# A change to a kernel

A Trainium2 kernel in Tile for eight cores. Each change is traced through the code before it is run; then its result is given, and at the end why.

## The inputs

From the reference program:

~~~python
kernel_name = 'mk_seq_preln_d1_jaxref_r8_046dd5'
~~~

The reference program's inputs, by name, type and shape, before any split over the cores:

~~~text
L0_attn_hidden_states: bfloat16 [8, 512, 256]
L0_attn_q_w: bfloat16 [2048, 256]
L0_attn_q_b: bfloat16 [2048]
L0_attn_k_w: bfloat16 [2048, 256]
L0_attn_k_b: bfloat16 [2048]
L0_attn_v_w: bfloat16 [2048, 256]
L0_attn_v_b: bfloat16 [2048]
L0_attn_a_w: bfloat16 [16, 256]
L0_attn_a_b: bfloat16 [16]
L0_attn_b_w: bfloat16 [16, 256]
L0_attn_b_b: bfloat16 [16]
L0_attn_og_w: bfloat16 [2048, 256]
L0_attn_o_w: bfloat16 [256, 2048]
L0_attn_o_b: bfloat16 [256]
L0_ffn_w_fc: bfloat16 [640, 256]
L0_ffn_w_proj: bfloat16 [256, 640]
~~~

## The kernel

This version passes the check below.

~~~python
import concourse.bass as bass
import concourse.tile as tile
from concourse import mybir
from concourse.masks import make_identity
F32 = mybir.dt.float32
BF16 = mybir.dt.bfloat16
AF = mybir.ActivationFunctionType
ALU = mybir.AluOpType
NH, D, H, L = 16, 128, 256, 512
NT = L // 128
HF = 640
NF = HF // 128
BLOCKS = [(0, 2), (2, 2)]
NB = len(BLOCKS)
LN_EPS = 1e-5
NORM_EPS2 = float(D) * 1e-24
def input_shard_spec():
    return {"L0_attn_hidden_states": (("core_a", "core_b", "hbm"), None, None)}
def kernel(tc, ins, outs):
    nc = tc.nc
    x_d = ins["L0_attn_hidden_states"][0]
    out_d = outs[0]
    import contextlib
    with contextlib.ExitStack() as es:
        cst = es.enter_context(tc.sbuf_pool(name="cst", bufs=1))
        wk = es.enter_context(tc.sbuf_pool(name="wk", bufs=4))
        ps = es.enter_context(tc.psum_pool(name="ps", bufs=4))
        dr = es.enter_context(tc.tile_pool(name="dr", bufs=1, space=bass.MemoryType.DRAM))
        def mm(shape, dtype=F32, name="mm"):
            return ps.tile(shape, dtype, tag="mm", name=name)
        def opb(c, shape, name="op"):
            return ps.tile(shape, F32, tag=f"op{c}", name=name, bufs=1)
        ET = mybir.EngineType
        es.enter_context(tc.manual_schedule(engines={ET.PE, ET.Activation, ET.DVE, ET.Pool, ET.SP}))
        xt = cst.tile([128, NT, H], BF16, name="xt")
        xv = x_d.rearrange("(t p) f -> p t f", p=128)
        nc.sync.dma_start(out=xt[:, 0:2, :], in_=xv[:, 0:2, :])
        nc.scalar.dma_start(out=xt[:, 2:4, :], in_=xv[:, 2:4, :])
        qkb_row = cst.tile([32, D], BF16, name="qkb_row")
        nc.scalar.dma_start(out=qkb_row[0:16, :], in_=ins["L0_attn_q_b"][:].rearrange("(h d) -> h d", d=D))
        nc.scalar.dma_start(out=qkb_row[16:32, :], in_=ins["L0_attn_k_b"][:].rearrange("(h d) -> h d", d=D))
        wT = {}
        for nm in ("q", "k", "v", "og"):
            wT[nm] = cst.tile([128, 2, NH * D], BF16, name=f"w{nm}T")
        bwT = cst.tile([128, 2, NH], BF16, name="bwT")
        owT = cst.tile([128, NH, H], BF16, name="owT")
        fcT = cst.tile([128, 2, HF], BF16, name="fcT")
        pjT = cst.tile([128, NF, H], BF16, name="pjT")
        vb = cst.tile([128, NH * D], BF16, name="vb")
        ob = cst.tile([128, H], BF16, name="ob")
        bb = cst.tile([128, NH], BF16, name="bb")
        def wload(nm, g):
            sl = slice(g * 512, (g + 1) * 512)
            nc.sync.dma_start_transpose(out=wT[nm][:, :, sl], in_=ins[f"L0_attn_{nm}_w"][sl, :])
        def wrest(nm):
            dst, src = {"ow": (owT, "L0_attn_o_w"), "fc": (fcT, "L0_ffn_w_fc"), "pj": (pjT, "L0_ffn_w_proj"),
                        "bw": (bwT, "L0_attn_b_w")}[nm]
            nc.sync.dma_start_transpose(out=dst[:], in_=ins[src][:, :])
        wload("q", 0)
        wload("k", 0)
        wrest("bw")
        nc.sync.dma_start(out=bb[:], in_=ins["L0_attn_b_b"][:].partition_broadcast(128))
        for g in range(1, 4):
            wload("q", g)
            wload("k", g)
        wload("v", 0)
        wload("og", 0)
        nc.sync.dma_start(out=vb[:], in_=ins["L0_attn_v_b"][:].partition_broadcast(128))
        nc.sync.dma_start(out=ob[:], in_=ins["L0_attn_o_b"][:].partition_broadcast(128))
        wrest("fc")
        wrest("pj")
        wrest("ow")
        late = [lambda: (wload("og", 1), wload("v", 1)), lambda: (wload("og", 2), wload("v", 2)),
                lambda: (wload("og", 3), wload("v", 3)), lambda: None]
        wz = cst.tile([128, 512], BF16, name="wz")
        nc.vector.memset(wz[:], 0.0)
        eps_t = cst.tile([128, 1], F32, name="eps_t")
        nc.vector.memset(eps_t[:], LN_EPS)
        ones_c = cst.tile([128, 1], BF16, name="ones_c")
        nc.vector.memset(ones_c[:], 1.0)
        ones_b = cst.tile([128, 128], BF16, name="ones_b")
        nc.vector.memset(ones_b[:], 1.0)
        dummy = cst.tile([128, 1], F32, name="dummy")
        nc.scalar.activation(dummy[:], eps_t[:], AF.Sqrt)
        ident = cst.tile([128, 128], BF16, name="ident")
        make_identity(nc, ident[:])
        mask = cst.tile([128, 64], BF16, name="mask")
        nc.gpsimd.memset(mask[:], 1.0)
        for c in range(2):
            half = mask[c * 64:(c + 1) * 64, :]
            nc.gpsimd.affine_select(out=half, in_=half, compare_op=ALU.is_ge, fill=0.0, base=0,
                                    pattern=[[1, 64]], channel_multiplier=-1)
        def warm(n, cols=512):
            wps = mm([128, 512], name="warm")
            for _ in range(n):
                nc.tensor.matmul(wps[:, 0:cols], lhsT=wz[:, 0:128], rhs=wz[:, 0:cols], start=True, stop=True)
        warm(10)
        I32 = mybir.dt.int32
        def rsqrt_steps(eng, w, y, n, nm):
            ti = wk.tile([128, n], I32, name=f"nt{nm}", bufs=2)
            a = wk.tile([128, n], F32, name=f"na{nm}", bufs=2)
            eng.tensor_scalar(ti[:], w.bitcast(I32), 1, None, ALU.arith_shift_right)
            yield
            eng.tensor_scalar(y.bitcast(I32), ti[:], -1.0, 1597463007.0, ALU.mult, ALU.add)
            yield
            for _ in range(2):
                eng.tensor_tensor(a[:], y, y, ALU.mult)
                yield
                eng.scalar_tensor_tensor(a[:], a[:], -0.5, w, ALU.mult, ALU.mult)
                yield
                eng.scalar_tensor_tensor(y, a[:], 1.5, y, ALU.add, ALU.mult)
                yield
        def normalize(eng, dst, src, mean, rs):
            if eng == "act":
                nb = wk.tile([128, 1], F32, name="nb")
                nc.vector.scalar_tensor_tensor(nb[:], mean, -1.0, rs, ALU.mult, ALU.mult)
                nc.scalar.activation(dst, src, AF.Identity, scale=rs, bias=nb[:])
            else:
                eng.tensor_scalar(dst, src, mean, rs, ALU.subtract, ALU.mult)
        hsT = cst.tile([128, 2, L], BF16, name="hsT")
        mv1 = cst.tile([128, NT, 2], F32, name="mv1")
        rs1 = cst.tile([128, NT], F32, name="rs1")
        def stats(t):
            st = wk.tile([128, 6], F32, name="st1")
            nc.vector.bn_stats(out=st[:], in_=xt[:, t, :])
            nc.vector.bn_aggr(out=mv1[:, t, :], in_=st[:])
        def std(half):
            hl = slice(2 * half, 2 * half + 2)
            nc.scalar.activation(rs1[:, hl], mv1[:, hl, 1], AF.Sqrt, bias=eps_t[:])
        def rstd(half):
            hl = slice(2 * half, 2 * half + 2)
            nc.vector.reciprocal(rs1[:, hl], rs1[:, hl])
        def norm_T(t, eng, copy):
            hs = wk.tile([128, H], BF16, name="hs1")
            normalize(eng, hs[:], xt[:, t, :], mv1[:, t, 0:1], rs1[:, t:t + 1])
            tp = mm([128, 2, 128], BF16, name="tp1")
            for kb in range(2):
                nc.tensor.transpose(tp[:, kb, :], hs[:, kb * 128:(kb + 1) * 128], ident[:])
            if t < 3:
                warm(1, 256)
            copy(hsT[:, :, t * 128:(t + 1) * 128], tp[:])
        stats(0)
        stats(1)
        std(0)
        stats(2)
        rstd(0)
        norm_T(0, nc.vector, nc.scalar.copy)
        stats(3)
        std(1)
        norm_T(1, "act", nc.scalar.copy)
        rstd(1)
        norm_T(2, nc.vector, nc.scalar.copy)
        norm_T(3, nc.vector, nc.vector.tensor_copy)
        bps = mm([128, 32], BF16, name="bps")
        nc.tensor.transpose(bps[:], qkb_row[:], ident[0:32, 0:32])
        qkb = cst.tile([128, 32], F32, name="qkb")
        nc.vector.tensor_copy(qkb[:], bps[:])
        side = []
        def pull(n):
            for _ in range(n):
                for one in list(side):
                    if one[1]:
                        one[1] -= 1
                        continue
                    try:
                        one[1] = next(one[0]) or 0
                        break
                    except StopIteration:
                        side.remove(one)
        def add(gen, rank=1):
            side.append([gen, 0, rank])
            side.sort(key=lambda one: one[2])
        qT = cst.tile([128, NH, L], BF16, name="qT")
        kT = cst.tile([128, NH, L], BF16, name="kT")
        ssq = {}
        rn = cst.tile([128, 4, 2, 4, NT], F32, name="rn")
        rqd = dr.tile([64, 128], BF16, name="rqd")
        rqbc = cst.tile([128, NH, L], BF16, name="rqbc")
        sqs = {}
        K_ON_DVE = (0, 1, 2, 3, 5, 8, 11, 14)
        Q_SQ_DVE = (4, 7, 9, 12, 15)
        def qk_proj(h):
            for j, (nm, dst) in enumerate(zip("qk", (qT, kT))):
                p = (opb(j, [128, L], name="qk") if h % 3 == 2 else mm([128, L], name="qk"))[:]
                for kb in range(2):
                    nc.tensor.matmul(p, lhsT=wT[nm][:, kb, h * D:(h + 1) * D], rhs=hsT[:, kb, :],
                                     start=kb == 0, stop=kb == 1)
                bias = qkb[:, j * 16 + h:j * 16 + h + 1]
                if j == 1 and h in K_ON_DVE:
                    nc.vector.tensor_scalar(dst[:, h, :], p, bias, None, ALU.add)
                    pull(1)
                else:
                    nc.scalar.activation(dst[:, h, :], p, AF.Identity, bias=bias)
        def qk_sq(h):
            for j in (1, 0):
                dst = (qT, kT)[j]
                sq = wk.tile([128, L], BF16, name=f"sq{j}")
                eng = nc.gpsimd if j == 0 and h not in Q_SQ_DVE else nc.vector
                eng.tensor_tensor(sq[:], dst[:, h, :], dst[:, h, :], ALU.mult)
                if eng is nc.vector:
                    pull(1)
                sqs[h, j] = sq
        def qk_sums(h):
            if h % 4 == 0:
                ssq[h // 4] = ps.tile([128, 2, 4, NT], F32, name="ssq", tag="y", bufs=2)
            for j in (1, 0):
                sq = sqs.pop((h, j))
                for t in range(NT):
                    nc.tensor.matmul(ssq[h // 4][:, j, h % 4, t:t + 1], lhsT=sq[:, t * 128:(t + 1) * 128],
                                     rhs=ones_c[:], start=True, stop=True)
        bz = cst.tile([128, NT, NH], F32, name="bz")
        beta = cst.tile([128, NH, NT], F32, name="beta")
        rkb = cst.tile([128, NH, NT], F32, name="rkb")
        def norm_begin(g):
            w = wk.tile([128, 32], F32, name="nw", bufs=2)
            nc.vector.tensor_scalar(w[:], ssq[g][:].rearrange("p a h t -> p (a h t)"), NORM_EPS2, None,
                                    ALU.max)
            return w
        def norm_steps(g, w):
            y = rn[:, g, :, :, :].rearrange("p a h t -> p (a h t)")
            yield from rsqrt_steps(nc.vector, w[:], y, 32, "n")
            rqb = wk.tile([128, 16], BF16, name="rqb", bufs=2)
            nc.vector.tensor_copy(rqb[:], rn[:, g, 0, :, :].rearrange("p h t -> p (h t)"))
            nc.vector.tensor_tensor(rkb[:, g * 4:(g + 1) * 4, :], rn[:, g, 1, :, :],
                                    beta[:, g * 4:(g + 1) * 4, :], ALU.mult)
            yield 2
            rqp = mm([16, 128], BF16, name="rqp")
            nc.tensor.transpose(rqp[:], rqb[:], ident[:])
            yield 2
            rqs = wk.tile([16, 128], BF16, name="rqs", bufs=2)
            nc.vector.tensor_copy(rqs[:], rqp[:])
            nc.sync.dma_start(out=rqd[g * 16:(g + 1) * 16, :], in_=rqs[:])
            src = rqd[g * 16:(g + 1) * 16, :].rearrange("a b -> (a b)")
            nc.sync.dma_start(out=rqbc[:, g * 4:(g + 1) * 4, :].rearrange("p h l -> p (h l)"),
                              in_=src.partition_broadcast(128))
            late.pop(0)()
            yield
        def beta_logits():
            bp = mm([128, NT, NH], name="bp")
            for t in range(NT):
                for kb in range(2):
                    nc.tensor.matmul(bp[:, t, :], lhsT=hsT[:, kb, t * 128:(t + 1) * 128], rhs=bwT[:, kb, :],
                                     start=kb == 0, stop=kb == 1)
            nc.vector.tensor_tensor(bz[:], bp[:], bb[:].unsqueeze(1).to_broadcast([128, NT, NH]), ALU.add)
        def betas():
            nc.scalar.activation(beta[:].rearrange("p h t -> p t h"), bz[:], AF.Softplus)
        tern = {}
        fsc = cst.tile([128, 1], F32, name="fsc")
        def tern_steps(w, nm):
            wf = w[:].rearrange("p a b -> p (a b)")
            n = wf.shape[1]
            C = n // 5
            lo = cst.tile([128, n], BF16, name=f"lo{nm}")
            I16 = mybir.dt.int16
            nc.vector.tensor_scalar(lo[:].bitcast(I16), wf.bitcast(I16), 0x7FFF, None, ALU.bitwise_and)
            yield 3
            p = mm([128, C], name=f"abp{nm}")
            for c in range(5):
                nc.tensor.matmul(p[:], lhsT=ones_b[:], rhs=lo[:, c * C:(c + 1) * C], start=c == 0, stop=c == 4)
            s = cst.tile([128, 1], F32, name=f"abs{nm}")
            junk = wk.tile([128, C], F32, name="junk", bufs=2)
            nc.scalar.activation(junk[:], p[:], AF.Copy, accum_out=s[:])
            yield 3
            m = cst.tile([128, 1], F32, name=f"mean{nm}")
            nc.vector.tensor_scalar(m[:], s[:], 1.0 / (n * 128), 1e-5, ALU.mult, ALU.max)
            yield
            th = cst.tile([128, 2], F32, name=f"th{nm}")
            nc.vector.tensor_scalar(th[:, 0:1], m[:], 0.7, None, ALU.mult)
            nc.vector.tensor_scalar(th[:, 1:2], m[:], -0.7, None, ALU.mult)
            yield
            nc.vector.tensor_scalar(lo[:], wf, th[:, 1:2], None, ALU.is_lt)
            yield
            nc.vector.tensor_scalar(wf, wf, th[:, 0:1], None, ALU.is_gt)
            yield
            for c in range(5):
                cs = slice(c * C, (c + 1) * C)
                nc.gpsimd.tensor_tensor(wf[:, cs], wf[:, cs], lo[:, cs], ALU.subtract)
                yield
            tern[nm] = m
        def tern_all():
            yield from tern_steps(fcT, "fc")
            yield from tern_steps(pjT, "pj")
            nc.vector.tensor_tensor(fsc[:], tern["fc"][:], tern["fc"][:], ALU.mult)
            nc.vector.tensor_tensor(fsc[:], fsc[:], tern["pj"][:], ALU.mult)
            yield
        x1 = cst.tile([128, NT, H], F32, name="x1")
        fin = cst.tile([128, NT, H], BF16, name="fin")
        hs2T = cst.tile([128, 2, L], BF16, name="hs2T")
        items = [(b, g) for b in range(NB) for g in range(4)]
        nj = len(items)
        vs, scs, pts, grs, ops, gos, ys = {}, {}, {}, {}, {}, {}, {}
        def v_piece(J, i):
            b, g = items[J]
            t = BLOCKS[b][0] + i
            p = opb(i, [128, 512], name="v")
            for kb in range(2):
                nc.tensor.matmul(p[:], lhsT=hsT[:, kb, t * 128:(t + 1) * 128],
                                 rhs=wT["v"][:, kb, g * 512:(g + 1) * 512], start=kb == 0, stop=kb == 1)
            v = wk.tile([128, 512], BF16, name="v_sb", bufs=4)
            nc.vector.tensor_tensor(v[:], p[:], vb[:, g * 512:(g + 1) * 512], ALU.add)
            vs[J, i] = v
        def stage_s(J):
            b, g = items[J]
            t0 = BLOCKS[b][0]
            sp = mm([128, 4, 2, 64], name="S")
            for hh in range(4):
                for t in range(2):
                    for c in range(2):
                        tk = slice((t0 + t) * 128 + c * 64, (t0 + t) * 128 + c * 64 + 64)
                        nc.tensor.matmul(sp[c * 64:(c + 1) * 64, hh, t, :], lhsT=kT[:, g * 4 + hh, tk],
                                         rhs=qT[:, g * 4 + hh, tk], start=True, stop=True, skip_group_check=True)
            scs[J] = sp, wk.tile([128, 4, 2, 64], BF16, name="sc", bufs=2)
        def stage_sc(J, pr):
            b, g = items[J]
            t0 = BLOCKS[b][0]
            sp, sc = scs[J]
            for hh in range(pr * 2, pr * 2 + 2):
                for t in range(2):
                    nc.scalar.activation(sc[:, hh, t, :], sp[:, hh, t, :], AF.Copy,
                                         scale=rkb[:, g * 4 + hh, t0 + t:t0 + t + 1])
        def stage_pt(J):
            pt = wk.tile([128, 8, 64], BF16, name="pt", bufs=2)
            nc.vector.tensor_tensor(pt[:], scs.pop(J)[1][:].rearrange("p h t i -> p (h t) i"),
                                    mask[:].unsqueeze(1).to_broadcast([128, 8, 64]), ALU.mult)
            pts[J] = pt
        def stage_pv(J):
            pt = pts.pop(J)
            op = [opb(c, [128, 8, 64]) for c in range(2)]
            for hh in range(4):
                for t in range(2):
                    for c in range(2):
                        nc.tensor.matmul(op[c][:, hh * 2 + t, :],
                                         lhsT=vs[J, t][c * 64:(c + 1) * 64, hh * D:(hh + 1) * D],
                                         rhs=pt[c * 64:(c + 1) * 64, hh * 2 + t, :], start=True, stop=True,
                                         skip_group_check=True)
            ops[J] = op
        def stage_og(J, pr):
            b, g = items[J]
            t0 = BLOCKS[b][0]
            p = mm([128, 2, 256], name="og")
            h0 = g * 4 + pr * 2
            for hh in range(2):
                for kb in range(2):
                    nc.tensor.matmul(p[:, hh, :], lhsT=wT["og"][:, kb, (h0 + hh) * D:(h0 + hh + 1) * D],
                                     rhs=hsT[:, kb, t0 * 128:t0 * 128 + 256], start=kb == 0, stop=kb == 1)
            gs = wk.tile([128, 2, 256], BF16, name="gs", bufs=3)
            nc.scalar.activation(gs[:], p[:], AF.Silu)
            if pr == 0:
                grs[J] = wk.tile([128, 4, 256], BF16, name="gr", bufs=3)
            nc.gpsimd.tensor_tensor(grs[J][:, pr * 2:pr * 2 + 2, :], gs[:],
                                    rqbc[:, h0:h0 + 2, t0 * 128:t0 * 128 + 256], ALU.mult)
        def stage_go(J, c):
            if c == 0:
                gos[J] = wk.tile([128, 8, 2, 64], BF16, name="go", bufs=2)
            gr = grs[J][:].rearrange("p h (t c i) -> p (h t) c i", t=2, c=2)
            nc.vector.tensor_tensor(gos[J][:, :, c, :], ops[J][c][:], gr[:, :, c, :], ALU.mult)
        def stage_y(J, hs, ts=(0, 1)):
            b, g = items[J]
            t0 = BLOCKS[b][0]
            go = gos[J]
            if b not in ys:
                ys[b] = ps.tile([128, 2, H], F32, name="y", tag="y", bufs=2)
                for t in range(2):
                    nc.tensor.matmul(ys[b][:, t, :], lhsT=ident[:], rhs=xt[:, t0 + t, :], start=t == 0, stop=False,
                                     skip_group_check=True)
                    nc.tensor.matmul(ys[b][:, t, :], lhsT=ident[:], rhs=ob[:], start=False, stop=False,
                                     skip_group_check=True)
            for hh in hs:
                h = g * 4 + hh
                for t in ts:
                    nc.tensor.matmul(ys[b][:, t, :], lhsT=go[:, hh * 2 + t, :, :].rearrange("p c i -> p (c i)"),
                                     rhs=owT[:, h, :], start=False, stop=h == NH - 1, skip_group_check=True)
        every = [cst.tile([128, nt, 8, H], BF16, name=f"every{b}") for b, (t0, nt) in enumerate(BLOCKS)]
        def send(b, i):
            t = BLOCKS[b][0] + i
            cc.remote_dma_broadcast_einops(every[b][:, i, :, :], fin[:, t, :], remote_sem=cc.sems[t],
                                           repeat="R p f -> S p R f")
            cc.wait_inc(cc.sems[t], 16, acquire=[every[b][:, i, :, :]])
            nc.sync.dma_start(out=out_d[:, t * 128:(t + 1) * 128, :].rearrange("r p f -> p r f"),
                              in_=every[b][:, i, :, :])
        def ffn_steps(b, tiles, last):
            t0 = BLOCKS[b][0]
            nt = len(tiles)
            N = nt * 128
            c0 = (t0 + tiles[0]) * 128
            mv = wk.tile([128, nt, 2], F32, name="mv2", bufs=2)
            rs = wk.tile([128, nt], F32, name="rs2", bufs=2)
            for n, i in enumerate(tiles):
                st = wk.tile([128, 6], F32, name="st2", bufs=2)
                nc.vector.bn_stats(out=st[:], in_=ys[b][:, i, :])
                yield
                nc.vector.bn_aggr(out=mv[:, n, :], in_=st[:])
                if last:
                    nc.scalar.activation(rs[:, n:n + 1], mv[:, n, 1:2], AF.Sqrt, bias=eps_t[:])
            yield
            if last:
                nc.vector.reciprocal(rs[:], rs[:])
                yield
            else:
                w = wk.tile([128, nt], F32, name="lw", bufs=2)
                nc.vector.tensor_scalar(w[:], mv[:, :, 1], LN_EPS, None, ALU.add)
                yield
                yield from rsqrt_steps(nc.vector, w[:], rs[:], nt, "l")
                yield 1
            hss = []
            for n, i in enumerate(tiles):
                hs = wk.tile([128, H], BF16, name="hs2")
                normalize(nc.vector if last else "act", hs[:], ys[b][:, i, :], mv[:, n, 0:1], rs[:, n:n + 1])
                hss.append(hs)
                yield
            if last:
                warm(3)
            else:
                yield 3
            for n, i in enumerate(tiles):
                t = t0 + i
                tp = mm([128, 2, 128], BF16, name="tp2")
                for kb in range(2):
                    nc.tensor.transpose(tp[:, kb, :], hss[n][:, kb * 128:(kb + 1) * 128], ident[:])
                nc.scalar.copy(hs2T[:, :, t * 128:(t + 1) * 128], tp[:])
                nc.scalar.copy(x1[:, t, :], ys[b][:, i, :])
                yield
            if not last:
                yield 3
            f = wk.tile([128, NF, N], BF16, name="f", bufs=2)
            for c in range(NF):
                fp = mm([128, N], name="fc")
                for kb in range(2):
                    nc.tensor.matmul(fp[:], lhsT=fcT[:, kb, c * 128:(c + 1) * 128],
                                     rhs=hs2T[:, kb, c0:c0 + N], start=kb == 0, stop=kb == 1)
                r = wk.tile([128, N], BF16, name="r")
                nc.scalar.activation(r[:], fp[:], AF.Relu)
                if last:
                    nc.vector.tensor_tensor(f[:, c, :], r[:], r[:], ALU.mult)
                else:
                    nc.gpsimd.tensor_tensor(f[:, c, :], r[:], r[:], ALU.mult)
                yield
            if not last:
                yield 4
            for n, i in enumerate(tiles):
                t = t0 + i
                pp = mm([128, H], name="pj")
                for c in range(NF):
                    nc.tensor.matmul(pp[:], lhsT=f[:, c, n * 128:(n + 1) * 128], rhs=pjT[:, c, :],
                                     start=c == 0, stop=c == NF - 1)
                yield 0 if last else 2
                nc.vector.scalar_tensor_tensor(fin[:, t, :], pp[:], fsc[:], x1[:, t, :], ALU.mult, ALU.add)
                send(b, i)
                yield
        for h in range(NH + 2):
            if h < NH:
                qk_proj(h)
            if 1 <= h <= NH:
                qk_sq(h - 1)
            if h >= 2:
                qk_sums(h - 2)
                if (h - 2) % 4 == 3:
                    add(norm_steps((h - 2) // 4, norm_begin((h - 2) // 4)), 0)
            if h == 2:
                beta_logits()
            if h == 4:
                betas()
            if h == 8:
                nc.scalar.activation(dummy[:], eps_t[:], AF.Silu)
                add(tern_all())
            if h == NH - 4:
                v_piece(0, 0)
            if h == NH - 3:
                v_piece(0, 1)
            if h == NH - 2:
                stage_og(0, 0)
            if h == NH - 1:
                stage_s(0)
                stage_sc(0, 0)
                stage_sc(0, 1)
                stage_og(0, 1)
            if h == NH:
                stage_og(1, 0)
                stage_pt(0)
            pull(2)
        stage_og(1, 1)
        for J in range(nj):
            more = J + 1 < nj
            ahead = J + 2 < nj
            if more:
                stage_s(J + 1)
                stage_sc(J + 1, 0)
            stage_pv(J)
            stage_go(J, 0)
            pull(1)
            stage_go(J, 1)
            pull(2)
            if ahead:
                stage_og(J + 2, 0)
                pull(1)
            if more:
                stage_sc(J + 1, 1)
                v_piece(J + 1, 0)
                pull(2)
                stage_pt(J + 1)
                pull(1)
                stage_y(J, (0, 1))
                pull(2)
                v_piece(J + 1, 1)
                pull(2)
                if ahead:
                    stage_og(J + 2, 1)
                    pull(2)
                stage_y(J, (2, 3))
            else:
                nc.scalar.activation(dummy[:], eps_t[:], AF.Sqrt)
                pull(10000)
                stage_y(J, range(4), (0,))
                stage_y(J, range(4), (1,))
                warm(3)
            pull(2)
            if J == 3:
                assert not late
                cc = es.enter_context(tc.collective(replica_groups=[list(range(8))],
                                                    shared_outs=[e[:] for e in every], sems=NT))
                add(ffn_steps(0, (0, 1), False))
        tail = [ffn_steps(1, (i,), True) for i in range(2)]
        while tail:
            for one in list(tail):
                if next(one, "done") == "done":
                    tail.remove(one)
~~~

## The check

Each version is built for the chip and then run in the instruction-level simulator with its race detector on. The run must end, and the outputs must be finite and agree with the reference within bounds. A version can fail by a data race, a semaphore race, a deadlock, NaN or inf, wrong values, a read of memory that it has not written, or a refusal by the build. The simulator fills memory that was never written with NaN and refuses most reads of bytes that still belong to an earlier tile. Tile gives a tile its slot at its first write; tiles of one tag take their slots in the order in which the code first writes them, while other ready work may be reordered; a deadlock over slots is found when the kernel is built.

## Change 1, to the kernel above

~~~diff
--- before.py
+++ after.py
@@ -10,7 +10,7 @@
 NT = L // 128
 HF = 640
 NF = HF // 128
-BLOCKS = [(0, 2), (2, 2)]
+BLOCKS = [(0, 1), (2,), (3,)]
 NB = len(BLOCKS)
 LN_EPS = 1e-5
 NORM_EPS2 = float(D) * 1e-24
@@ -158,18 +158,20 @@
         side = []
         def pull(n):
             for _ in range(n):
-                for one in list(side):
-                    if one[1]:
-                        one[1] -= 1
-                        continue
+                ready = [one for one in side if not one[1]]
+                for one in side:
+                    one[1] = max(one[1] - 1, 0)
+                for one in sorted(ready, key=lambda one: one[3]):
                     try:
                         one[1] = next(one[0]) or 0
+                        turn[0] += 1
+                        one[3] = turn[0]
                         break
                     except StopIteration:
                         side.remove(one)
-        def add(gen, rank=1):
-            side.append([gen, 0, rank])
-            side.sort(key=lambda one: one[2])
+        turn = [0]
+        def add(gen):
+            side.append([gen, 0, None, 0])
         qT = cst.tile([128, NH, L], BF16, name="qT")
         kT = cst.tile([128, NH, L], BF16, name="kT")
         ssq = {}
@@ -286,100 +288,99 @@
         x1 = cst.tile([128, NT, H], F32, name="x1")
         fin = cst.tile([128, NT, H], BF16, name="fin")
         hs2T = cst.tile([128, 2, L], BF16, name="hs2T")
-        items = [(b, g) for b in range(NB) for g in range(4)]
+        items = []
+        for b, tl in enumerate(BLOCKS):
+            n = 8 // len(tl)
+            items += [(b, list(range(h, h + n)), tl) for h in range(0, NH, n)]
         nj = len(items)
         vs, scs, pts, grs, ops, gos, ys = {}, {}, {}, {}, {}, {}, {}
         def v_piece(J, i):
-            b, g = items[J]
-            t = BLOCKS[b][0] + i
+            b, hl, tl = items[J]
+            t = tl[i % len(tl)]
+            h0 = hl[0] if len(tl) == 2 else hl[4 * i]
             p = opb(i, [128, 512], name="v")
             for kb in range(2):
                 nc.tensor.matmul(p[:], lhsT=hsT[:, kb, t * 128:(t + 1) * 128],
-                                 rhs=wT["v"][:, kb, g * 512:(g + 1) * 512], start=kb == 0, stop=kb == 1)
+                                 rhs=wT["v"][:, kb, h0 * D:h0 * D + 512], start=kb == 0, stop=kb == 1)
             v = wk.tile([128, 512], BF16, name="v_sb", bufs=4)
-            nc.vector.tensor_tensor(v[:], p[:], vb[:, g * 512:(g + 1) * 512], ALU.add)
-            vs[J, i] = v
+            nc.vector.tensor_tensor(v[:], p[:], vb[:, h0 * D:h0 * D + 512], ALU.add)
+            for hh in range(4):
+                vs[J, h0 + hh, t] = v[:, hh * D:(hh + 1) * D]
+        def pairs(J):
+            b, hl, tl = items[J]
+            return [(h, t) for h in hl for t in tl]
         def stage_s(J):
-            b, g = items[J]
-            t0 = BLOCKS[b][0]
-            sp = mm([128, 4, 2, 64], name="S")
-            for hh in range(4):
-                for t in range(2):
-                    for c in range(2):
-                        tk = slice((t0 + t) * 128 + c * 64, (t0 + t) * 128 + c * 64 + 64)
-                        nc.tensor.matmul(sp[c * 64:(c + 1) * 64, hh, t, :], lhsT=kT[:, g * 4 + hh, tk],
-                                         rhs=qT[:, g * 4 + hh, tk], start=True, stop=True, skip_group_check=True)
-            scs[J] = sp, wk.tile([128, 4, 2, 64], BF16, name="sc", bufs=2)
+            sp = mm([128, 8, 64], name="S")
+            for n, (h, t) in enumerate(pairs(J)):
+                for c in range(2):
+                    tk = slice(t * 128 + c * 64, t * 128 + c * 64 + 64)
+                    nc.tensor.matmul(sp[c * 64:(c + 1) * 64, n, :], lhsT=kT[:, h, tk], rhs=qT[:, h, tk],
+                                     start=True, stop=True, skip_group_check=True)
+            scs[J] = sp, wk.tile([128, 8, 64], BF16, name="sc", bufs=2)
         def stage_sc(J, pr):
-            b, g = items[J]
-            t0 = BLOCKS[b][0]
             sp, sc = scs[J]
-            for hh in range(pr * 2, pr * 2 + 2):
-                for t in range(2):
-                    nc.scalar.activation(sc[:, hh, t, :], sp[:, hh, t, :], AF.Copy,
-                                         scale=rkb[:, g * 4 + hh, t0 + t:t0 + t + 1])
+            for n, (h, t) in list(enumerate(pairs(J)))[pr * 4:pr * 4 + 4]:
+                nc.scalar.activation(sc[:, n, :], sp[:, n, :], AF.Copy, scale=rkb[:, h, t:t + 1])
         def stage_pt(J):
             pt = wk.tile([128, 8, 64], BF16, name="pt", bufs=2)
-            nc.vector.tensor_tensor(pt[:], scs.pop(J)[1][:].rearrange("p h t i -> p (h t) i"),
-                                    mask[:].unsqueeze(1).to_broadcast([128, 8, 64]), ALU.mult)
+            nc.vector.tensor_tensor(pt[:], scs.pop(J)[1][:], mask[:].unsqueeze(1).to_broadcast([128, 8, 64]),
+                                    ALU.mult)
             pts[J] = pt
         def stage_pv(J):
             pt = pts.pop(J)
             op = [opb(c, [128, 8, 64]) for c in range(2)]
-            for hh in range(4):
-                for t in range(2):
-                    for c in range(2):
-                        nc.tensor.matmul(op[c][:, hh * 2 + t, :],
-                                         lhsT=vs[J, t][c * 64:(c + 1) * 64, hh * D:(hh + 1) * D],
-                                         rhs=pt[c * 64:(c + 1) * 64, hh * 2 + t, :], start=True, stop=True,
-                                         skip_group_check=True)
+            for n, (h, t) in enumerate(pairs(J)):
+                for c in range(2):
+                    cs = slice(c * 64, (c + 1) * 64)
+                    nc.tensor.matmul(op[c][:, n, :], lhsT=vs[J, h, t][cs, :], rhs=pt[cs, n, :], start=True,
+                                     stop=True, skip_group_check=True)
             ops[J] = op
         def stage_og(J, pr):
-            b, g = items[J]
-            t0 = BLOCKS[b][0]
-            p = mm([128, 2, 256], name="og")
-            h0 = g * 4 + pr * 2
-            for hh in range(2):
+            b, hl, tl = items[J]
+            hl = hl[pr * len(hl) // 2:(pr + 1) * len(hl) // 2]
+            tok = slice(tl[0] * 128, (tl[-1] + 1) * 128)
+            N = len(tl) * 128
+            p = mm([128, len(hl), N], name="og")
+            for n, h in enumerate(hl):
                 for kb in range(2):
-                    nc.tensor.matmul(p[:, hh, :], lhsT=wT["og"][:, kb, (h0 + hh) * D:(h0 + hh + 1) * D],
-                                     rhs=hsT[:, kb, t0 * 128:t0 * 128 + 256], start=kb == 0, stop=kb == 1)
-            gs = wk.tile([128, 2, 256], BF16, name="gs", bufs=3)
+                    nc.tensor.matmul(p[:, n, :], lhsT=wT["og"][:, kb, h * D:(h + 1) * D], rhs=hsT[:, kb, tok],
+                                     start=kb == 0, stop=kb == 1)
+            gs = wk.tile([128, len(hl), N], BF16, name=f"gs{len(tl)}", bufs=3)
             nc.scalar.activation(gs[:], p[:], AF.Silu)
             if pr == 0:
-                grs[J] = wk.tile([128, 4, 256], BF16, name="gr", bufs=3)
-            nc.gpsimd.tensor_tensor(grs[J][:, pr * 2:pr * 2 + 2, :], gs[:],
-                                    rqbc[:, h0:h0 + 2, t0 * 128:t0 * 128 + 256], ALU.mult)
+                grs[J] = wk.tile([128, 8, 2, 64], BF16, name="gr", bufs=3)
+            gr = grs[J][:, pr * 4:pr * 4 + 4, :, :].rearrange("p n c i -> p (n c i)")
+            nc.gpsimd.tensor_tensor(gr.rearrange("p (h l) -> p h l", l=N), gs[:], rqbc[:, hl[0]:hl[-1] + 1, tok],
+                                    ALU.mult)
         def stage_go(J, c):
             if c == 0:
                 gos[J] = wk.tile([128, 8, 2, 64], BF16, name="go", bufs=2)
-            gr = grs[J][:].rearrange("p h (t c i) -> p (h t) c i", t=2, c=2)
-            nc.vector.tensor_tensor(gos[J][:, :, c, :], ops[J][c][:], gr[:, :, c, :], ALU.mult)
-        def stage_y(J, hs, ts=(0, 1)):
-            b, g = items[J]
-            t0 = BLOCKS[b][0]
+            nc.vector.tensor_tensor(gos[J][:, :, c, :], ops[J][c][:], grs[J][:, :, c, :], ALU.mult)
+        def stage_y(J, half):
+            b, hl, tl = items[J]
             go = gos[J]
             if b not in ys:
-                ys[b] = ps.tile([128, 2, H], F32, name="y", tag="y", bufs=2)
-                for t in range(2):
-                    nc.tensor.matmul(ys[b][:, t, :], lhsT=ident[:], rhs=xt[:, t0 + t, :], start=t == 0, stop=False,
+                ys[b] = ps.tile([128, len(tl), H], F32, name="y", tag="y", bufs=2)
+                for i, t in enumerate(tl):
+                    nc.tensor.matmul(ys[b][:, i, :], lhsT=ident[:], rhs=xt[:, t, :], start=i == 0, stop=False,
                                      skip_group_check=True)
-                    nc.tensor.matmul(ys[b][:, t, :], lhsT=ident[:], rhs=ob[:], start=False, stop=False,
+                    nc.tensor.matmul(ys[b][:, i, :], lhsT=ident[:], rhs=ob[:], start=False, stop=False,
                                      skip_group_check=True)
-            for hh in hs:
-                h = g * 4 + hh
-                for t in ts:
-                    nc.tensor.matmul(ys[b][:, t, :], lhsT=go[:, hh * 2 + t, :, :].rearrange("p c i -> p (c i)"),
-                                     rhs=owT[:, h, :], start=False, stop=h == NH - 1, skip_group_check=True)
-        every = [cst.tile([128, nt, 8, H], BF16, name=f"every{b}") for b, (t0, nt) in enumerate(BLOCKS)]
+            for n, (h, t) in list(enumerate(pairs(J)))[half * 4:half * 4 + 4]:
+                nc.tensor.matmul(ys[b][:, tl.index(t), :], lhsT=go[:, n, :, :].rearrange("p c i -> p (c i)"),
+                                 rhs=owT[:, h, :], start=False, stop=h == NH - 1, skip_group_check=True)
+        every = [cst.tile([128, nt, 8, H], BF16, name=f"every{b}")
+                 for b, nt in enumerate(map(len, BLOCKS))]
         def send(b, i):
-            t = BLOCKS[b][0] + i
+            t = BLOCKS[b][i]
             cc.remote_dma_broadcast_einops(every[b][:, i, :, :], fin[:, t, :], remote_sem=cc.sems[t],
                                            repeat="R p f -> S p R f")
             cc.wait_inc(cc.sems[t], 16, acquire=[every[b][:, i, :, :]])
             nc.sync.dma_start(out=out_d[:, t * 128:(t + 1) * 128, :].rearrange("r p f -> p r f"),
                               in_=every[b][:, i, :, :])
-        def ffn_steps(b, tiles, last):
+        def ffn_steps(b, last):
             t0 = BLOCKS[b][0]
+            tiles = range(len(BLOCKS[b]))
             nt = len(tiles)
             N = nt * 128
             c0 = (t0 + tiles[0]) * 128
@@ -455,7 +456,7 @@
             if h >= 2:
                 qk_sums(h - 2)
                 if (h - 2) % 4 == 3:
-                    add(norm_steps((h - 2) // 4, norm_begin((h - 2) // 4)), 0)
+                    add(norm_steps((h - 2) // 4, norm_begin((h - 2) // 4)))
             if h == 2:
                 beta_logits()
             if h == 4:
@@ -480,47 +481,47 @@
             pull(2)
         stage_og(1, 1)
         for J in range(nj):
+            b = items[J][0]
             more = J + 1 < nj
             ahead = J + 2 < nj
             if more:
                 stage_s(J + 1)
                 stage_sc(J + 1, 0)
             stage_pv(J)
+            pull(1)
             stage_go(J, 0)
             pull(1)
             stage_go(J, 1)
-            pull(2)
+            pull(1)
             if ahead:
                 stage_og(J + 2, 0)
+            if more:
+                stage_sc(J + 1, 1)
+            if ahead:
+                stage_og(J + 2, 1)
                 pull(1)
             if more:
-                stage_sc(J + 1, 1)
                 v_piece(J + 1, 0)
                 pull(2)
                 stage_pt(J + 1)
                 pull(1)
-                stage_y(J, (0, 1))
+                stage_y(J, 0)
                 pull(2)
                 v_piece(J + 1, 1)
                 pull(2)
-                if ahead:
-                    stage_og(J + 2, 1)
-                    pull(2)
-                stage_y(J, (2, 3))
+                stage_y(J, 1)
             else:
                 nc.scalar.activation(dummy[:], eps_t[:], AF.Sqrt)
                 pull(10000)
-                stage_y(J, range(4), (0,))
-                stage_y(J, range(4), (1,))
+                stage_y(J, 0)
+                stage_y(J, 1)
                 warm(3)
-            pull(2)
-            if J == 3:
-                assert not late
-                cc = es.enter_context(tc.collective(replica_groups=[list(range(8))],
-                                                    shared_outs=[e[:] for e in every], sems=NT))
-                add(ffn_steps(0, (0, 1), False))
-        tail = [ffn_steps(1, (i,), True) for i in range(2)]
-        while tail:
-            for one in list(tail):
-                if next(one, "done") == "done":
-                    tail.remove(one)
+            pull(3)
+            if items[J][1][-1] == NH - 1 and more:
+                if b == 0:
+                    assert not late
+                    cc = es.enter_context(tc.collective(replica_groups=[list(range(8))],
+                                                        shared_outs=[e[:] for e in every], sems=NT))
+                add(ffn_steps(b, False))
+        add(ffn_steps(NB - 1, True))
+        pull(10000)
~~~

### Trace

1. The diff in order, no judgement.
 - `BLOCKS` becomes `[(0, 1), (2,), (3,)]`, lists of token tiles; `NB` is 3.
 - `pull`/`add`: the ranks go. Every waiting generator counts down on each pull, and the ready one with the oldest turn runs.
 - `items` carries head lists. `v_piece`, `stage_s`, `stage_sc`, `stage_pt`, `stage_pv`, `stage_og`, `stage_go` and `stage_y` index (head, tile) pairs. New tags `gs2` and `gs1`; `gr` is now `[128, 8, 2, 64]`; `ys` has three tiles in PSUM tag `y` (bufs=2).
 - `every`, `send` and `ffn_steps` take tiles from `BLOCKS[b]`.
 - `add(norm_steps(...))` loses rank 0.
 - The J loop has pulls moved, `stage_og(J + 2, 1)` earlier, `ffn_steps` queued at the end of each block, and the last one drained by `pull(10000)`.

2. Items and shapes. Block 0: n = 8 // 2 = 4, four items with heads 0-3, 4-7, 8-11, 12-15 and tiles (0, 1). Blocks 1 and 2: n = 8, two items each (heads 0-7 and 8-15). `nj` is 8. Item 4 has pairs (0,2)..(7,2). `v_piece(4, 1)` takes `hl[4]` = 4, so keys (4, 4..7, 2) exist and `stage_pv(4)` finds all eight. In `stage_og(4, 0)`, `hl` is 0..3, N = 128 and `p` is `[128, 4, 128]` F32, 2 KiB, one bank. The `gr` slice has 4*128 = 512 elements, split as h=4, l=128, matching `rqbc[:, 0:4, 256:384]`. For item 0 it splits as h=2, l=256, whose element order (h, t, c, i) agrees with pair order. Indices and shapes agree.

3. Operands. The Pool multiply in `stage_og` reads `gs` and `rqbc` and writes `gr`, all SBUF, so the PSUM ban on that engine is not touched. `gs1` adds 3 slots of 1 KiB; the growth is small.

4. Does `ys[2]` wait for ever on `ys[0]`'s slot? Pulls per trip at J=4 and J=5 are 1+1+1+1+2+1+2+2+3 = 14, so 28 before J=6. `ffn_steps(0, False)` takes three steps of statistics, one for `w`, eight in `rsqrt_steps`, then `yield 1` (one idle pull), two normalizes, `yield 3` (three idle pulls) and two transpose/copy steps. Counting the `yield` steps, the last read, `nc.scalar.copy(x1[:, t, :], ys[b][:, i, :])`, comes on pull 22. That is before `stage_y(6, 0)` first writes `ys[2]`, provided the older generators have ended by then. This closes.

5. Does the ranking change let a consumer be issued before its producer's step? The lengths of `norm_steps` (Ng): steps 1-8 are `rsqrt_steps`; step 9 writes `rkb` and yields 2; step 10 transposes and yields 2; step 11 issues the DMA into `rqbc[:, g * 4:(g + 1) * 4, :]` and runs `late.pop(0)()`. `tern_all` (T) yields 3 on steps 1 and 2, has steps 3-11 for `fc`, and repeats the pattern for `pj` from step 12. N0 is added at h=5, T at h=8, N1 at h=9, N2 at h=13, N3 at h=17, each after that trip's `qk` pulls. The pulls are `pull(2)` each trip, one for h in `K_ON_DVE`, one for the k square, and one if h-1 is in `Q_SQ_DVE`.

6. N0 by hand.
 - h=5: steps 1-2. h=6: 3-5. h=7: 6-8.
 - h=8: step 9, two idle pulls, then T1 (turn 0 is oldest) and N0 step 10.
 - h=9: an idle pull, then N1 step 1 and T2.
 - h=10: N0 step 11, N1 step 2, N0 ends and N1 step 3 runs in the same pull, T3.
 `stage_og(0, 0)` at h=14 reads heads 0-1, written at h=10. This closes.

7. N1 by hand.
 - h=11: N1 4, T4, N1 5, T5.
 - h=12: N1 6, T6, N1 7.
 - h=13: T7, N1 8; N2 is added; N2 1, T8.
 - h=14: N1 9, N2 2, T9, N1 10.
 - h=15: N2 3, T10, N1 11.
 `stage_og(1, 0)` at h=16 reads heads 4-5 of `rqbc`, whose DMA was issued at the end of h=15. It closes by a single trip.

8. N2 by hand.
 - h=16: N2 4, T11, then `stage_og(1, 0)` and `stage_pt(0)`; in the closing pulls N1 ends and N2 5 runs, then T12 with wait 3.
 - h=17: N3 is added; N3 1 (turn 0), N2 6.
 - J=0: `stage_pv(0)`, `pull(1)` gives N3 2 (T's wait reaches 0); after `stage_go(0, 0)`, T13; after `stage_go(0, 1)`, N2 7.
 The next line is `stage_og(J + 2, 0)`, that is `stage_og(2, 0)`, with `hl` = 8..11 cut to 8..9. N2 stands at step 7 of 11.

9. What does that call read? `nc.gpsimd.tensor_tensor(..., gs[:], rqbc[:, hl[0]:hl[-1] + 1, tok], ALU.mult)` reads `rqbc[:, 8:10, 0:256]`. The only writer of heads 8-11 is N2's `nc.sync.dma_start(out=rqbc[:, g * 4:(g + 1) * 4, :]...)` at step 11, with four steps and two idle waits still to go. `rqbc` is a `cst` tile with no memset. The framework takes dependencies from accesses already issued, so the later DMA is a write after this read, not something the read waits for. `stage_og(2, 1)` follows with no pull between and reads heads 10-11 in the same state.

10. Could the count be off enough to save it? From N2's `add` to that read there are 2+4+3+4+2+3 = 18 pulls. N2 alone needs 11 steps plus 4 waiting pulls, 15, which fits only while it loses at most three pulls to the others. Under the old ranks the norm generators came before T, and N1 was older than N2. Under the new turns T takes 6 of the 18, N1 takes 3 and N3 takes 2, which leaves N2 its 7. The gap of four steps is no off-by-one matter.

11. Remaining places. `wT["og"]` for heads 8-11 is loaded by the second `late` entry, run by N1 step 11 at h=15, so the matmuls of `stage_og(2, 0)` have their weights. `stage_sc(2, 0)` at J=1 needs N2 step 9 for `rkb`; J=0 has 11 more pulls shared among T, N2 and N3, so that is a separate count and no earlier fault. In the `mm` tag, S(1) is released by `stage_sc(1, 1)`, which is issued between the two `og` tiles, with four slots; no cycle shows.

12. Weighing. The read of `rqbc` heads 8-11 before any write is fixed by issue order and so is certain on every schedule. No build refusal or slot cycle was found ahead of it. NaN in the output would be only its consequence; the read itself of never-written SBUF is met first. The forecast is a read of memory that was not written.

Verdict before the run: it reads memory that it has not written, or goes out of bounds (chance of passing: 4 in 100).

### Result

The version read memory that it had not written, or went out of bounds.

~~~text
concourse.bass_interp.WorkerFailure: Worker process crashed during simulation: 1 (exit code 1), 2 (exit code 1), 3 (exit code 1), 4 (exit code 1), 5 (exit code 1), 6 (exit code 1), 7 (exit code 1), 8 (exit code 1)
Worker 1 raised RuntimeError: Attempt to read data for sbuf tensor rqbc_230 (id: 42) accessed memory that's uninitialized
(The other workers' errors are in this exception's `raised`, and on stderr.)
~~~

## Trying a fix

Step 9 found this fault: the message's sbuf tensor `rqbc_230` is `rqbc`, whose heads 8-9 `stage_og(2, 0)` reads while N2 stands at step 7 of 11. Workers 1 to 8 are the cores. The repair tried here lets norm generators run ahead of `tern_all` again, with turns inside each rank.

~~~diff
--- before.py
+++ after.py
@@ -162,5 +162,5 @@
                 for one in side:
                     one[1] = max(one[1] - 1, 0)
-                for one in sorted(ready, key=lambda one: one[3]):
+                for one in sorted(ready, key=lambda one: (one[2], one[3])):
                     try:
                         one[1] = next(one[0]) or 0
@@ -171,6 +171,6 @@
                         side.remove(one)
         turn = [0]
-        def add(gen):
-            side.append([gen, 0, None, 0])
+        def add(gen, rank=1):
+            side.append([gen, 0, rank, 0])
         qT = cst.tile([128, NH, L], BF16, name="qT")
         kT = cst.tile([128, NH, L], BF16, name="kT")
@@ -457,5 +457,5 @@
                 qk_sums(h - 2)
                 if (h - 2) % 4 == 3:
-                    add(norm_steps((h - 2) // 4, norm_begin((h - 2) // 4)))
+                    add(norm_steps((h - 2) // 4, norm_begin((h - 2) // 4)), 0)
             if h == 2:
                 beta_logits()
~~~

N2 reaches step 10 in h=16 and step 11 in the first pull of J=0, before `stage_og(2, 0)`. N3 reaches step 11 by the end of J=0, before `stage_og(3, 0)`. The risk is that `tern_all` is delayed: it still ends in J=2, before `ffn_steps(0, False)` is queued, and that generator's last `ys[0]` read stays at pull 22 of 28. A hidden slot or collective fault in the new blocks remains possible. Chance of passing: 85 in 100.

The patched version passed the check.

The pass confirms that all reads of `rqbc` and `rkb` now follow their writes, and that the new order has no slot deadlock; the failing version had none either, since a slot deadlock is found at the build and that version reached the simulator. The patched version was not run on a chip. The patch cures the fault by issue order. It gives up the equal turns between `norm_steps` and `tern_all`; turns within a rank stay. The three hunks were tested only together, and the order still rests on pull counts.

## Why change 1 failed

The rule that decides the case is that Tile takes dependencies from accesses in program order: a DMA issued after the Pool multiply is a write after that read, and the read cannot wait for it. Before the change, `side.sort(key=lambda one: one[2])` with rank 0 for the norm generators kept the write first.

A chip would be harmed (not run): by the code, the multiply takes leftover SBUF bytes as the norm factors of those heads.

The trace in hindsight. Steps 8 and 9 decided it, and both hold. Recounting every pull from h=5 to J=0 gives the same sequence, and the 18 pulls split as step 10 says. The 14 pulls per trip and pull 22 of step 4, and the 11 pulls of step 11, also hold. The first result settles the doubt in step 5, whether the new order lets a consumer precede its producer. The failing run stopped before it reached step 11's open `rkb` count, but the same recount closes it and step 4's proviso about older generators: N2 step 9 runs in J=0, before `stage_sc(2, 0)`, and the older generators end before J=4. In the patched version both come out well too. No step rested on left-out lines.

To carry over. When a change alters which queued generator a `pull` runs, recount the pulls each producer gets before the first issued read of its output, because Tile orders a read only after writes already issued.
